# A change to a kernel

A Trainium2 kernel in raw Bass for eight cores. Each change is traced through the code before it is run; then its result is given, and at the end why.

## The inputs

From the reference program:

~~~python
kernel_name = 'mk_recurrent_d1_jaxref_4096_7d1c74'
def setup_inputs(seed: int = 0):
    np.random.seed(seed)
    _w = jnp.asarray
    def _L0_attn_setup():
        import jax, jax.numpy as jnp
        import numpy as np
        from jax import lax
        BLOCK_LEN = 128
        NEG_INF = -1000000000.0
        key = jax.random.key(seed)
        ks = jax.random.split(key, 8)
        N, L, Dm = (2, 8192, 4096)
        W, H, dh = (1024, 16, 64)
        s = lambda fan: 1.0 / np.sqrt(fan)
        return {'inputs': jax.random.normal(ks[0], (N, L, Dm), jnp.float32), 'conv_w': jax.random.normal(ks[1], (3, Dm, 3 * W), jnp.float32) * s(3 * Dm), 'conv_b': jnp.zeros((3 * W,), jnp.float32), 'wq': jax.random.normal(ks[2], (W, H, dh), jnp.float32) * s(W), 'bq': jnp.zeros((H, dh), jnp.float32), 'wk': jax.random.normal(ks[3], (W, H, dh), jnp.float32) * s(W), 'bk': jnp.zeros((H, dh), jnp.float32), 'wv': jax.random.normal(ks[4], (W, H, dh), jnp.float32) * s(W), 'bv': jnp.zeros((H, dh), jnp.float32), 'wo': jax.random.normal(ks[5], (H, dh, W), jnp.float32) * s(H * dh), 'bo': jnp.zeros((W,), jnp.float32), 'proj_w': jax.random.normal(ks[6], (W, Dm), jnp.float32) * s(W), 'proj_b': jnp.zeros((Dm,), jnp.float32)}
    _L0_attn_in = _L0_attn_setup()
    def _L0_ffn_setup():
        import jax, jax.numpy as jnp
        import numpy as np
        K_TOP = 8
        key = jax.random.key(seed)
        k1, k2, k3 = jax.random.split(key, 3)
        B, S, H, E = (4, 4096, 4096, 64)
        hidden_states = jax.random.normal(k1, (B, S, H), dtype=jnp.float32)
        router_weight = jax.random.normal(k2, (E, H), dtype=jnp.float32)
        router_bias = jnp.zeros((E,), dtype=jnp.float32)
        expert_bias = jax.random.normal(k3, (E, H), dtype=jnp.float32) * 0.1
        return {'hidden_states': hidden_states, 'router_weight': router_weight, 'router_bias': router_bias, 'expert_bias': expert_bias}
    _L0_ffn_in = _L0_ffn_setup()
    _d = {
        "L0_attn_inputs": _L0_attn_in["inputs"],
        "L0_attn_conv_w": _L0_attn_in["conv_w"],
        "L0_attn_conv_b": _L0_attn_in["conv_b"],
        "L0_attn_wq": _L0_attn_in["wq"],
        "L0_attn_bq": _L0_attn_in["bq"],
        "L0_attn_wk": _L0_attn_in["wk"],
        "L0_attn_bk": _L0_attn_in["bk"],
        "L0_attn_wv": _L0_attn_in["wv"],
        "L0_attn_bv": _L0_attn_in["bv"],
        "L0_attn_wo": _L0_attn_in["wo"],
        "L0_attn_bo": _L0_attn_in["bo"],
        "L0_attn_proj_w": _L0_attn_in["proj_w"],
        "L0_attn_proj_b": _L0_attn_in["proj_b"],
        "L0_ffn_router_weight": _L0_ffn_in["router_weight"],
        "L0_ffn_router_bias": _L0_ffn_in["router_bias"],
        "L0_ffn_expert_bias": _L0_ffn_in["expert_bias"],
    }
    _x0 = _d["L0_attn_inputs"]
    _d["L0_attn_inputs"] = jax.random.normal(jax.random.fold_in(jax.random.key(seed), 1), (2, 4096, 4096), dtype=_x0.dtype)
    del _x0
    return _d
~~~

## The kernel

This version passes the check below. Parts that the changes do not touch are left out, as marked.

~~~python
import contextlib
import numpy as np
import concourse.bass as bass
import concourse.mybir as mybir
from concourse.bass_utils import run_bass_kernel_spmd
F32 = mybir.dt.float32
BF16 = mybir.dt.bfloat16
AF = mybir.ActivationFunctionType
ALU = mybir.AluOpType
AX = mybir.AxisListType
D = 4096
NCH = 32
EPS = 1e-5
NF = 3
NU = 3
LOOK = 2
UNITS = 8
B_V = 0
B_F = 131072
B_U = B_F + NF * 6144
B_CV = B_U + NU * 4096
CVR = 8
B_KH = B_CV + CVR * 2048
B_TA = B_KH + 16384
B_TB = B_TA + 2048
B_PB = B_TB + 2048
B_PT = B_PB + 2048
B_QR = B_PT + 2048
AL_BYTES = B_QR + 2048
class Sem:
    def __init__(self, es, nc, name):
        self.h = es.enter_context(nc.semaphore(name))
        self.n = 0
class Eng:
    def __init__(self, sem):
        self.sem = sem
        self.ops = []
        self.got = {}
    def wait(self, *toks):
        for t in toks:
            if t is None:
                continue
            s, v = t
            if self.got.get(s.h.name, 0) >= v:
                continue
            self.got[s.h.name] = v
            self.ops.append(lambda e, s=s, v=v: e.wait_ge(s.h, v))
    def do(self, f, *toks, tok=False):
        self.wait(*toks)
        if not tok:
            self.ops.append(f)
            return None
        self.sem.n += 1
        self.ops.append(lambda e: f(e).then_inc(self.sem.h, 1))
        return (self.sem, self.sem.n)
    def dma(self, sem, out, in_, *toks):
        self.wait(*toks)
        sem.n += 16
        self.ops.append(lambda e: e.dma_start(out=out, in_=in_).then_inc(sem.h, 16))
        return (sem, sem.n)
    def run(self, e):
        for f in self.ops:
            f(e)
def build_program():
    nc = bass.Bass("TRN2", target_bir_lowering=False)
    def din(name, shape):
        return nc.dram_tensor(name, shape, F32, kind="ExternalInput").ap()
    d_x = din("x", [8, 128, D])
    d_xe = din("xe", [2, D])
    d_cw = din("cw", [24, 8, 128, 1536])
    d_wq = din("wq", [8, 128, 1024])
    d_wk = din("wk", [8, 128, 1024])
    d_wv = din("wv", [1024, 1024])
    d_wo = din("wo", [1024, 1024])
    d_pw = din("pw", [1024, D])
    d_rw = din("rw", [128, 2048])
    d_eb = din("eb", [64, D])
    d_cb = din("cbT", [128, 24])
    d_bq = din("bqT", [128, 8])
    d_bk = din("bkT", [128, 8])
    d_bv = din("bvT", [128, 8])
    d_bo = din("boT", [128, 8])
    d_pb = din("pb", [32, 128])
    d_rb = din("rbT", [128, 1])
    d_i128 = din("i128", [128, 128])
    d_mask4 = din("mask4", [128, 512])
    d_ones = din("ones2", [64, 128])
    d_out = nc.dram_tensor("out", [8, 128, D], F32, kind="ExternalOutput").ap()
    def dint(name, shape):
        return nc.dram_tensor(name, shape, BF16, kind="Internal").ap()
    d_qh = dint("qhs", [128, 8192])
    d_pt = dint("pts", [16, 128, 1024])
    d_pbs = nc.dram_tensor("pbs", [2, 32, 128], BF16, kind="Internal").ap()
    with contextlib.ExitStack() as es:
        def sb(name, shape, dt):
            return es.enter_context(nc.sbuf_tensor(name, shape, dt))
        t_i128 = sb("tI128", [128, 128], BF16)
        t_i128f = sb("tI128f", [128, 128], F32)
        t_mask4 = sb("tMask4", [128, 512], BF16)
        t_ones = sb("tOnes", [128, 128], BF16)
        t_pb = sb("tPb", [32, 128], F32)
        t_pbh = sb("tPbh", [32, 128], BF16)
        t_pbl = sb("tPbl", [32, 128], BF16)
        t_cbT = sb("tCbT", [128, 24], F32)
        t_bqT = sb("tBqT", [128, 8], F32)
        t_bkT = sb("tBkT", [128, 8], F32)
        t_bvT = sb("tBvT", [128, 8], F32)
        t_boT = sb("tBoT", [128, 8], F32)
        t_rbT = sb("tRbT", [128, 1], F32)
        t_mv = sb("tMv", [128, 18], F32)
        t_sd = sb("tSd", [128, 9], F32)
        t_rh = sb("tRh", [128, 9], F32)
        t_nmh = sb("tNmh", [128, 9], F32)
        t_eps = sb("tEps", [128, 1], F32)
        t_wsum = sb("tWsum", [128, 8], F32)
        t_sc = sb("tSc", [128, 8], F32)
        t_scb = sb("tScb", [128, 8], F32)
        t_wmT = sb("tWmT", [64, 1024], BF16)
        t_edge = sb("tEdge", [128, 64], F32)
        t_nm = sb("tNm", [128, 32], F32)
        t_rs = sb("tRs", [128, 32], F32)
        t_rr = sb("tRr", [128, 32], F32)
        AL = sb("AL", [128, AL_BYTES // 2], BF16)
        PS = es.enter_context(nc.psum_tensor("PS", [128, 4096], F32))
        def bfv(off, cols, parts=128):
            return AL[0:parts, off // 2:off // 2 + cols]
        def f32v(off, cols, parts=128):
            return AL[0:parts, off // 2:off // 2 + 2 * cols].bitcast(F32)
        def bank(b, n=1):
            return PS[:, 512 * b:512 * (b + n)]
        xn = f32v(B_V, 8 * D).rearrange("p (j f) -> p j f", j=8)
        vreg = bfv(B_V, 65536).rearrange("p (j c f) -> p j c f", j=8, c=NCH)
        fsl = [f32v(B_F + 6144 * i, 1536).rearrange("p (t f) -> p t f", t=3) for i in range(NF)]
        fq = [f32v(B_F + 6144 * i, 1024) for i in range(NF)]
        usl = [bfv(B_U + 4096 * i, 2048).rearrange("p (v c f) -> p v c f", v=4, c=4) for i in range(NU)]
        uq = [bfv(B_U + 4096 * i, 1024) for i in range(NU)]
        cvr = [bfv(B_CV + 2048 * i, 1024) for i in range(CVR)]
        kh = bfv(B_KH, 8192).rearrange("p (c t) -> p c t", c=8)
        ta = f32v(B_TA, 512)
        tb = f32v(B_TB, 512)
        xe = f32v(B_F, D, 2)
        rwT = f32v(B_CV, 2048).rearrange("p (c e) -> p c e", c=NCH)
        stats = f32v(B_CV + 8192, 9 * 48)
        esb = [f32v(B_KH + 4160 * i, 516) for i in range(2)]
        osb = [f32v(B_KH + 4160 * i + 2080, 516) for i in range(2)]
        lgT = f32v(B_KH, 512)
        lgt = f32v(B_KH + 4096, 512)
        t8a = f32v(B_KH + 6144, 64)
        nm8 = f32v(B_KH + 6400, 8)
        rs8 = f32v(B_KH + 6432, 8)
        ts8 = f32v(B_KH + 6464, 8)
        def vslice(c0, n):
            return [vreg[:, j, c0:c0 + n, :].rearrange("p c f -> p (c f)") for j in range(8)]
        wvb = [kh[:, c, :] for c in range(8)]
        oT = vslice(0, 4)
        wob = vslice(4, 4)
        ptl = [vreg[:, n // 2, 8 + 4 * (n % 2):12 + 4 * (n % 2), :].rearrange("p c f -> p (c f)")
               for n in range(16)]
        vh = vslice(16, 4)
# ... lines 160 to 166 left out
        pbhl = AL[64:128, B_U // 2:B_U // 2 + D]
        stg = [f32v(B_F + 4096 * i, 1024) for i in range(4)]
        xg = [vreg[:, 4 + i, 8:16, :].rearrange("p c f -> p (c f)").bitcast(F32) for i in range(4)]
        gw = [vreg[:, i, 8:16, :].rearrange("p c f -> p (c f)").bitcast(F32) for i in range(4)]
        sem = {}
        def S(name):
            if name not in sem:
                sem[name] = Sem(es, nc, name)
            return sem[name]
        PE, DV, AC, GP, SY = (Eng(S(n)) for n in ("cPE", "cDV", "cAC", "cGP", "cSY"))
        def mm(out, lhsT, rhs, start, stop, *toks, tok=False, skip=False):
            return PE.do(lambda e: e.matmul(out, lhsT, rhs, start=start, stop=stop,
                                            skip_group_check=skip), *toks, tok=tok)
        def tr(out, in_, ident, *toks, tok=False):
            return PE.do(lambda e: e.transpose(out, in_, ident), *toks, tok=tok)
        def tt(eng, out, a, b, op, *toks, tok=True):
            return eng.do(lambda e: e.tensor_tensor(out, a, b, op), *toks, tok=tok)
        def act(out, in_, func, *toks, bias=0.0, scale=1.0, accum=None, tok=True):
            if accum is None:
                return AC.do(lambda e: e.activation(out, in_, func, bias=bias, scale=scale),
                             *toks, tok=tok)
            return AC.do(lambda e: e.activation(out, in_, func, bias=bias, scale=scale,
                                                accum_out=accum), *toks, tok=tok)
        k_xe = SY.dma(S("sXE"), xe, d_xe)
        k_x = [[SY.dma(S(f"sX{j}{h}"), xn[:, j, 2048 * h:2048 * h + 2048],
                       d_x[j][:, 2048 * h:2048 * h + 2048]) for h in range(2)]
               for j in (0, 4, 1, 5, 2, 6, 3, 7)]
        k_x = [k_x[i] for i in (0, 2, 4, 6, 1, 3, 5, 7)]
        k_rw = SY.dma(S("sRW"), rwT.rearrange("p c e -> p (c e)"), d_rw)
        k_i128f = AC.dma(S("sC0"), t_i128f[:], d_i128)
        for t, d in ((t_cbT, d_cb), (t_bqT, d_bq), (t_bkT, d_bk),
                     (t_bvT, d_bv), (t_boT, d_bo), (t_rbT, d_rb), (t_pb, d_pb)):
            AC.dma(S("sC1"), t[:], d)
        k_c1 = (S("sC1"), S("sC1").n)
        for t, d in ((t_i128[:], d_i128), (t_mask4[:], d_mask4), (t_ones[64:128, :], d_ones)):
            GP.dma(S("sC2"), t, d)
        k_c2 = (S("sC2"), S("sC2").n)
        k_eps = DV.do(lambda e: e.memset(t_eps[:], 4.0 * EPS), tok=True)
        def ln_stats(j, src, rows, loads, c0, c1):
            s0 = 48 * j
            k = None
            for c in range(c0, c1):
                k = DV.do(lambda e, c=c: e.bn_stats(stats[rows, s0 + 6 * c:s0 + 6 * c + 6],
                                                    src[rows, 512 * c:512 * c + 512]),
                          loads[c * len(loads) // 8], tok=(c == 7))
            return k
        def ln_var(j, rows, k):
            s0 = 48 * j
            k = DV.do(lambda e: e.bn_aggr(t_mv[rows, 2 * j:2 * j + 2], stats[rows, s0:s0 + 48]),
                      k, tok=True)
            return act(t_sd[rows, j:j + 1], t_mv[rows, 2 * j + 1:2 * j + 2], AF.Sqrt, k, k_eps,
                       bias=t_eps[rows, :], scale=4.0)
        def ln_coef(j, rows, k):
            k = DV.do(lambda e: e.reciprocal(t_rh[rows, j:j + 1], t_sd[rows, j:j + 1]), k, tok=True)
            return DV.do(lambda e: e.tensor_scalar(t_nmh[rows, j:j + 1], t_mv[rows, 2 * j:2 * j + 1],
                                                   t_rh[rows, j:j + 1], -1.0, ALU.mult, ALU.mult),
                         k, tok=True)
        def ln_apply(j, src, rows, k, n, qs=None):
            w = D // n
            out = []
            for q in range(n) if qs is None else qs:
                sl = src[rows, w * q:w * q + w]
                out.append(act(sl, sl, AF.Identity, k, bias=t_nmh[rows, j:j + 1],
                               scale=t_rh[rows, j:j + 1]))
            return out
        r2 = slice(0, 2)
        k = ln_var(8, r2, ln_stats(8, xe, r2, [k_xe], 0, 8))
        k_xen = ln_apply(8, xe, r2, ln_coef(8, r2, k), 1)[0]
        ed = PS[:, 0:64].rearrange("p (c s) -> p c s", c=NCH)
        for c in range(NCH):
            k_ed = tr(ed[:, c, :], xe[0:2, 128 * c:128 * c + 128], t_i128f[0:2, 0:2],
                      k_xen, k_i128f, tok=(c == NCH - 1))
        all_r = slice(0, 128)
        k_xn = [None] * 8
        k_sd = None
        for i in range(8):
            j = (i % 2) * 4 + i // 2
            ln_stats(j, xn[:, j, :], all_r, k_x[j], 0, 2)
            if i:
                jp = ((i - 1) % 2) * 4 + (i - 1) // 2
                k_xn[jp] = ln_apply(jp, xn[:, jp, :], all_r, ln_coef(jp, all_r, k_sd), 4)
            k_sd = ln_var(j, all_r, ln_stats(j, xn[:, j, :], all_r, k_x[j], 2, 8))
            if i == 1:
                k_edge = act(t_edge[:], PS[:, 0:64], AF.Identity, k_ed)
        k_co7 = ln_coef(7, all_r, k_sd)
        k_xn[7] = ln_apply(7, xn[:, 7, :], all_r, k_co7, 4, [0])
        W_AT = {30: 0, 34: 1, 38: 2, 42: 3, 53: 4, 55: 5, 57: 6, 59: 7}
        stream = []
        ui = []
        nu = 0
        slot = -1000
        for p in range(24):
            for g in range(UNITS):
                if g == 2 and p in (8, 16):
                    stream += [("q" if p == 8 else "k", 0, i) for i in range(UNITS)]
                    slot = 0 if p == 16 else slot
                if slot in W_AT:
                    stream.append(("w", 0, W_AT[slot]))
                stream.append(("conv", p, g))
                slot += 1
        for kind, _, _ in stream:
            ui.append(nu % NU)
            nu += kind != "w"
        f_free = [[k_ed] for _ in range(NF)]
        u_free = [None] * NU
        tb_free = [None]
        u_ready = [None] * len(stream)
        def prep(n):
            if n >= len(stream):
                return
            kind, p, g = stream[n]
            f, u = n % NF, ui[n]
            if kind == "conv":
                k = SY.dma(S(f"sF{f}"), fsl[f].rearrange("p t f -> p (t f)"), d_cw[p, g], *f_free[f])
                us = usl[u].rearrange("p v c f -> p v (c f)")
                k1 = act(us[:, 0::3, :], fsl[f][:, 0::2, :], AF.Copy, k, u_free[u], scale=2.0)
                st = tb
                k2 = tt(DV, st, fsl[f][:, 0, :], fsl[f][:, 2, :], ALU.add, k, tb_free[0])
                tt(DV, us[:, 1, :], st, fsl[f][:, 1, :], ALU.add, k2, u_free[u], tok=False)
                k3 = tt(DV, us[:, 2, :], st, fsl[f][:, 1, :], ALU.subtract)
                f_free[f] = [k1, k3]
                tb_free[0] = k3
                u_ready[n] = [k1, k3]
            elif kind == "w":
                k = SY.dma(S(f"sF{f}"), fq[f], d_wv[128 * g:128 * g + 128, :], *f_free[f])
                rd["wv"] = GP.do(lambda e: e.tensor_copy(wvb[g], fq[f]), k, a[7 if g < 4 else 15]["s0"],
                                 a[7 if g < 4 else 15]["s1"], tok=True)
                f_free[f] = [rd["wv"]]
            else:
                src = d_wq if kind == "q" else d_wk
                k = SY.dma(S(f"sF{f}"), fq[f], src[g], *f_free[f])
                k1 = DV.do(lambda e: e.tensor_copy(uq[u], fq[f]), k, u_free[u], tok=True)
                f_free[f] = [k1]
                u_ready[n] = [k1]
        drip = []
        def dripped(n):
            for _ in range(n):
                if drip:
                    drip.pop(0)()
        p_lg = bank(4)
        bE, bO = bank(6), bank(7)
        k_ecopy = k_ocopy = None
        k_v = [None] * NCH
        k_rt = [None] * NCH
        k_eo = [None] * NCH
        k_pool = [None] * NCH
        eo_free = [[None], [None]]
        k_pass = {}
        rd = {}
        u_next = 0
        def h2(a):
            return a.rearrange("p (h f) -> p h f", h=2)
        b_free = [None] * 4
        k_m = [None] * 4
        def conv0(n, cc):
            _, p, g = stream[n]
            u = ui[n]
            c = 4 * g + cc
            PE.wait(*u_ready[n])
            PE.wait(*k_v[c])
            for v in (1, 2, 0, 3):
                k_m[v] = mm(h2(bank(v)), usl[u][:, v, cc, :], vreg[:, 2 * v:2 * v + 2, c, :],
                            c == 0, c == NCH - 1, tok=(cc == 3 and (v == 3 or g == UNITS - 1)))
            if cc == 3:
                u_free[u] = k_m[3]
        def conv_unit(n):
            _, p, g = stream[n]
            u = ui[n]
            PE.wait(*u_ready[n])
            for v in (1, 2, 0, 3):
                if g == 0:
                    PE.wait(b_free[v])
                for cc in range(4):
                    k_m[v] = mm(h2(bank(v)), usl[u][:, v, cc, :],
                                vreg[:, 2 * v:2 * v + 2, 4 * g + cc, :],
                                g == 0 and cc == 0, g == UNITS - 1 and cc == 3,
                                tok=(cc == 3 and (v == 3 or g == UNITS - 1)))
            u_free[u] = k_m[3]
            return k_m[3]
        PE.wait(k_edge)
        for st_ in range(NCH + 3):
            c = st_
            if c in (1, 2):
                prep(c - 1)
            if c in (3, 4, 5):
                k_xn[7] += ln_apply(7, xn[:, 7, :], all_r, k_co7, 4, [c - 2])
            if c < NCH:
                i = c % 2
                for j in range(4):
                    k = tr(bE[:, 128 * j:128 * j + 128], xn[:, j, 128 * c:128 * c + 128],
                           t_i128f[:], k_xn[j][c // 8], k_ecopy, tok=(j == 3))
                k_te = k
                for j in range(4):
                    k = tr(bO[:, 128 * j:128 * j + 128], xn[:, 4 + j, 128 * c:128 * c + 128],
                           t_i128f[:], k_xn[4 + j][c // 8], k_ocopy, tok=(j == 3))
                k_to = k
                k_ecopy = act(esb[i][:, 0:512], bE, AF.Copy, k_te, *eo_free[i])
                k_ocopy = act(osb[i][:, 1:513], bO, AF.Copy, k_to)
                GP.do(lambda e, i=i, c=c: e.tensor_copy(esb[i][:, 512:513], t_edge[:, 2 * c + 1:2 * c + 2]),
                      k_edge, *eo_free[i])
                k_p = GP.do(lambda e, i=i, c=c: e.tensor_copy(osb[i][:, 0:1], t_edge[:, 2 * c:2 * c + 1]),
                            tok=True)
                E0, E1 = esb[i][:, 0:512], esb[i][:, 1:513]
                O0, O1 = osb[i][:, 0:512], osb[i][:, 1:513]
                def vout(v):
                    return vreg[:, 2 * v:2 * v + 2, c, :]
                tt(DV, vout(1), h2(E0), h2(O1), ALU.add, k_ecopy, k_ocopy, tok=False)
                tt(DV, vout(2), h2(O1), h2(E0), ALU.subtract, tok=False)
                k_v0 = tt(GP, vout(0), h2(O0), h2(O1), ALU.subtract, k_ecopy, k_ocopy, k_p)
                k_v[c] = (tt(DV, vout(3), h2(E0), h2(E1), ALU.subtract, k_p), k_v0)
                k_eo[c] = (k_ecopy, k_ocopy)
            c = st_ - 1
            if 0 <= c < NCH:
                i = c % 2
                mm(p_lg[0:64, :], rwT[:, c, :], esb[i][:, 0:512], c == 0, c == NCH - 1,
                   k_eo[c][0], k_rw, skip=True)
                k_rt[c] = mm(p_lg[64:128, :], rwT[:, c, :], osb[i][:, 1:513], c == 0, c == NCH - 1,
                             k_eo[c][1], tok=True, skip=True)
                eo_free[i] = [*k_v[c], k_rt[c]]
            c = st_ - 3
            if c >= 0:
                if c % 4 == 0:
                    prep(c // 4 + LOOK)
                conv0(c // 4, c % 4)
        n_done = UNITS
        k = act(t_pbh[:], t_pb[:], AF.Copy, k_c1)
        k = tt(DV, t_pbl[:], t_pb[:], t_pbh[:], ALU.subtract, k)
        SY.dma(S("sPB"), d_pbs[0], t_pbh[:], k)
        k_pbs = SY.dma(S("sPB"), d_pbs[1], t_pbl[:])
        k_lgfree = DV.do(lambda e: e.tensor_scalar(lgT, p_lg, 2.0, t_rbT[:], ALU.mult, ALU.add),
                         k_rt[NCH - 1], *k_v[NCH - 1], tok=True)
        lgt3 = lgt.rearrange("p (j f) -> p j f", j=8)
        t8a3 = t8a.rearrange("p (j k) -> p j k", j=8)
        def each(f, n, *toks):
            k = None
            for j in range(n):
                k = DV.do(lambda e, j=j: f(e, j), *toks, tok=(j == n - 1))
            return k
        def router_pe1(pb_):
            k = None
            for j in range(4):
                k = tr(pb_[:, 128 * j:128 * j + 128], lgT[:, 128 * j:128 * j + 128],
                       t_i128f[:], k_lgfree, tok=(j == 3))
            rd["k"] = DV.do(lambda e: e.tensor_copy(
                lgt.rearrange("p (e j f) -> p j e f", e=2, j=4),
                pb_.rearrange("p (j e f) -> p j e f", e=2, j=4)), k, tok=True)
            return rd["k"]
        def r_max():
            rd["k"] = DV.do(lambda e: e.reduce_max(nm8, lgt3, axis=AX.X, negate=True), rd["k"], tok=True)
        def r_sub():
            rd["k"] = each(lambda e, j: e.tensor_scalar(lgt3[:, j, :], lgt3[:, j, :],
                                                        nm8[:, j:j + 1], None, ALU.add), 8, rd["k"])
        def r_exp():
            rd["k"] = act(lgt, lgt, AF.Exp, rd["k"])
        def r_top():
            rd["k"] = each(lambda e, j: e.max(t8a3[:, j, :], lgt3[:, j, :]), 8, rd["k"])
        def r_sum():
            DV.do(lambda e: e.reduce_sum(ts8, t8a3, axis=AX.X), rd["k"])
            k = DV.do(lambda e: e.reduce_sum(rs8, lgt3, axis=AX.X), tok=True)
            rd["k"] = DV.do(lambda e: e.reciprocal(rs8, rs8), k, tok=True)
        def r_keep():
            k = tt(DV, t_wsum[:], ts8, rs8, ALU.mult, rd["k"])
            k = DV.do(lambda e: e.scalar_tensor_tensor(t_sc[:], t_wsum[:], 2.0, t_rh[:, 0:8],
                                                       ALU.mult, ALU.mult), k, tok=True)
            k = tt(DV, t_scb[:], t_sc[:], t_mv[:, 0:16:2], ALU.mult, k)
            rd["sc"] = DV.do(lambda e: e.tensor_scalar(t_scb[:], t_scb[:], -1.0, None, ALU.mult),
                             k, tok=True)
            rd["k"] = each(lambda e, j: e.scalar_tensor_tensor(
                lgt3[:, j, :], lgt3[:, j, :], t8a[:, 8 * j + 7:8 * j + 8], lgt3[:, j, :],
                ALU.is_ge, ALU.mult), 8)
        def r_norm():
            rd["k"] = each(lambda e, j: e.tensor_scalar(lgt3[:, j, :], lgt3[:, j, :],
                                                        rs8[:, j:j + 1], None, ALU.mult), 8, rd["k"])
        def router_pe2(pa, pb_):
            k = None
            for j in range(8):
                dst = (pa, pb_)[j // 4][0:64, 128 * (j % 4):128 * (j % 4) + 128]
                k = tr(dst, lgt3[:, j, :], t_i128f[:], rd["k"], tok=(j % 4 == 3))
                if j % 4 == 3:
                    h = j // 4
                    rd["wm"] = DV.do(lambda e, h=h, b_=(pa, pb_)[h]: e.tensor_copy(
                        t_wmT[:, 512 * h:512 * h + 512], b_[0:64, :]), k, tok=True)
            return rd["wm"]
        cv_tok = {}
        cv_free = [k_rt[NCH - 1]] * CVR
        def b8(z):
            return z.rearrange("p (b t) -> p b t", b=8)
        def eo(z, e):
            return z.rearrange("p (b e t) -> p b e t", b=8, e=2)[:, :, e, :]
        def evac(p):
            i = p % CVR
            ka = act(ta, bank(1), AF.Identity, k_m[1], cv_tok.get(p - 1), bias=t_cbT[:, p:p + 1])
            kb = tt(DV, tb, bank(2), ta, ALU.add, k_m[2], ka, tb_free[0])
            kd = tt(DV, ta, ta, bank(2), ALU.subtract)
            k0 = tt(DV, eo(cvr[i], 0), b8(bank(0)), b8(tb), ALU.add, k_m[0], kb, cv_free[i])
            k3 = tt(DV, eo(cvr[i], 1), b8(ta), b8(bank(3)), ALU.subtract, k_m[3], kd)
            b_free[:] = [k0, ka, kd, k3]
            cv_tok[p] = k3
            tb_free[0] = k0
        def proj_unit(n, kind, g, cv0):
            u = ui[n]
            pr = 4 + 2 * (g % 2)
            PE.wait(*u_ready[n])
            PE.wait(pj_free[g % 2])
            k = None
            for kc in range(8):
                for h in range(2):
                    k = mm(bank(pr + h), uq[u][:, 128 * kc:128 * kc + 128],
                           cvr[(cv0 + kc) % CVR][:, 512 * h:512 * h + 512],
                           kc == 0, kc == 7, cv_tok[cv0 + kc], tok=(kc == 7 and h == 1))
            u_free[u] = k
# ... lines 478 to 488 left out
        def blk2(a, b):
            return a[:, 128 * b:128 * b + 128]
# ... lines 491 to 493 left out
        NHB = 16
# ... lines 495 to 498 left out
        def q_load(n):
            if n < NHB:
                h, b = divmod(n, 8)
                src = d_qh.rearrange("p (c t) -> p c t", c=8)[:, 4 * h:4 * h + 4,
                                                              128 * b:128 * b + 128]
                kq_ld[n] = GP.dma(S(f"sQR{n % 2}"), qr[n % 2], src, k_qsp,
                                  a[n - 2]["s1"] if n >= 2 else None)
        def at_s(n):
            h, b = divmod(n, 8)
            if n == 0:
                PE.wait(k_kh, k_c2)
            else:
                PE.wait(a[n - 1]["nrm"])
            PE.wait(kq_ld[n])
            for par in range(2):
                mm(bS[par], t_i128[:], t_mask4[:], True, False)
# ... lines 515 to 521 left out
        def at_max(n):
            for par in range(2):
                o = 16 * (n % 2) + 4 * par
                a[n][f"max{par}"] = DV.do(lambda e, par=par, o=o: e.reduce_max(
                    t_nm[:, o:o + 4], bS[par].rearrange("p (q t) -> p q t", q=4),
                    axis=AX.X, negate=True), a[n][f"s{par}"], tok=True)
        def at_exp(n, par):
            for q in range(4):
                o = 16 * (n % 2) + 4 * par + q
                z = bS[par][:, 128 * q:128 * q + 128]
                a[n]["exp"] = act(z, z, AF.Exp, a[n][f"max{par}"], bias=t_nm[:, o:o + 1],
                                  accum=t_rs[:, o:o + 1], tok=(q == 3))
        def at_nrm(n):
            o = 16 * (n % 2)
            k = DV.do(lambda e: e.reciprocal(t_rr[:, o:o + 8], t_rs[:, o:o + 8]), a[n]["exp"], tok=True)
            if n >= 1:
                DV.wait(a[n - 1]["t"])
            a[n]["nrm"] = tt(DV, pbf.rearrange("p (q t) -> p q t", q=8),
                             bS2.rearrange("p (q t) -> p q t", q=8),
                             t_rr[:, o:o + 8].unsqueeze(2).to_broadcast([128, 8, 128]), ALU.mult, k)
        def at_t(n):
            PE.wait(a[n]["nrm"])
            if n >= 1:
                PE.wait(a[n - 1]["pts"])
            for z in range(8):
                a[n]["t"] = tr(bT[:, 128 * z:128 * z + 128], pbf[:, 128 * z:128 * z + 128],
                               t_i128[:], tok=(z == 7))
        def at_pts(n):
            if n >= 1:
                AC.wait(a[n - 1]["sp"])
            a[n]["pts"] = act(pts, bT, AF.Copy, a[n]["t"])
            a[n]["sp"] = GP.dma(S("sPS"), d_pt[n], pts, a[n]["pts"])
        def side_pe(slot):
            for n in range(NHB):
                if s_at[n] + 3 == slot:
                    at_t(n)
            for n in range(NHB):
                if s_at[n] == slot:
                    at_s(n)
        def side_rest(slot):
            for n in range(NHB):
                if s_at[n] + 3 == slot:
                    at_pts(n)
                if s_at[n] + 1 == slot:
                    at_exp(n, 1)
                    at_nrm(n)
                if s_at[n] == slot:
                    at_max(n)
                    at_exp(n, 0)
        evac(0)
        k_unit23 = []
        slot = None
        PE.wait(k_lgfree)
        for n in range(UNITS, len(stream)):
            kind, p, g = stream[n]
# ... lines 577 to 610 left out
        def staged(eng, dst, src, *toks):
            i = st_n[0] % 4
            st_n[0] += 1
            rows = slice(0, dst.shape[0])
            k = SY.dma(S(f"sST{i}"), stg[i][rows, :], src, *st_free[i])
            if eng is AC:
                k = act(dst, stg[i][rows, :], AF.Copy, k, *toks)
            else:
                k = eng.do(lambda e: e.tensor_copy(dst, stg[i][rows, :]), k, *toks, tok=True)
            st_free[i] = [k]
            return k
        def stage_pw(eng, i, kc, *toks):
            return staged(eng, pwb[i][kc], d_pw[128 * kc:128 * kc + 128, 1024 * i:1024 * i + 1024], *toks)
# ... lines 624 to 629 left out
        for i in range(2):
            k_pb = SY.dma(S("sPB2"), pbhl[i:i + 1, :],
                          d_pbs[i].rearrange("(o a) b -> o (a b)", o=1), k_pbs, k_z)
        PE.wait(a[NHB - 1]["nrm"], a[NHB - 1]["pts"], rd["wv"])
        vfree = [(), ()]
        k_vh = []
        def values(b):
            pr = 4 + 2 * (b % 2)
            PE.wait(*vfree[b % 2])
            for h in range(2):
                for kc in range(8):
# ... lines 641 to 649 left out
        def at_pv(n):
            h, b = divmod(n, 8)
            dst = bank(h)
            PE.wait(k_pt[n], k_vh[b][h])
            PE.wait(*(b_free if b == 0 else [a[n - 1]["o"]]))
            for q in range(4):
                for par in range(2):
# ... lines 657 to 668 left out
        def wo_group(G):
            PE.wait(a[4 * G + 3]["o"], a[4 * G + 11]["o"], k_wo)
            for c in range(8):
                dst = bank(2 + c % 2)
                PE.wait(w_free[c % 2])
                for kc in range(8):
                    k = mm(dst, wob[kc][:, 128 * c:128 * c + 128], oT[kc][:, 512 * G:512 * G + 512],
# ... lines 676 to 697 left out
        NM = 32
        NX = 4
        def piece(m):
            i, r = divmod(m, 8)
            return r // 2 + 4 * (r % 2), i
# ... lines 703 to 709 left out
        def load(m):
            if m < NM:
                t, i = piece(m)
                w = (o_tok[m - NX],) if m >= NX else (last["pv"],)
                x_tok[m] = SY.dma(S(f"sXG{m % NX}"), xg[m % NX],
                                  d_x[t][:, 1024 * i:1024 * i + 1024], *w)
        def finish(m):
            t, ci = piece(m)
            i = m % 4
            m_tok[m] = tt(DV, gw[i], bank(4 * (m % 2), 2), gw[i], ALU.mult, g_tok[m], s_tok[m])
            o_tok[m] = tt(GP, gw[i], gw[i], xg[i], ALU.add, m_tok[m], x_tok[m])
            load(m + NX)
            w_tok[m] = SY.dma(S(f"sOUT{i}"), d_out[t][:, 1024 * ci:1024 * ci + 1024], gw[i], o_tok[m])
        for m in range(NX):
            load(m)
        PE.wait(last["o"], a[7]["o"], *vfree[0], *vfree[1], k_eb, k_pb)
        DV.wait(last["pv"], rd["sc"])
        for m in range(NM):
            t, ci = piece(m)
            i = m % 4
            sb0 = 4 * (m % 2)
            if m >= 2:
                PE.wait(z_tok[m - 2], m_tok[m - 2])
            PE.wait(*k_ao[0], *k_ao[1], k_pwl[ci])
            for h in range(2):
                c0 = 1024 * ci + 512 * h
# ... lines 736 to 751 left out
        finish(NM - 1)
        SY.wait(*w_tok[NM - 4:])
        with nc.Block() as blk:
            blk.sync(SY.run)
# ... lines 756 to 760 left out
def _prep(inputs):
    f32 = np.float32
    def arr(name):
        return np.asarray(inputs[name], f32)
    def cont(z):
        return np.ascontiguousarray(z)
    x = arr("L0_attn_inputs").reshape(8192, D)
    cw = cont(arr("L0_attn_conv_w").reshape(3, 8, 4, 128, 24, 128).transpose(4, 1, 3, 0, 2, 5)
              .reshape(24, 8, 128, 1536))
    def heads(name):
        return cont(arr(name).reshape(8, 128, 8, 128).transpose(2, 1, 0, 3).reshape(8, 128, 1024))
    pos = np.concatenate([2 * np.arange(64), 2 * np.arange(64) + 1])
    m1 = np.where(pos[None, :] <= pos[:, None], f32(0.0), f32(-1e9)).astype(f32)
    common = dict(
        cw=cw, wq=heads("L0_attn_wq"), wk=heads("L0_attn_wk"),
        wv=cont(arr("L0_attn_wv").reshape(1024, 1024)),
        wo=cont(arr("L0_attn_wo").reshape(1024, 1024)),
        pw=cont(arr("L0_attn_proj_w")),
        rw=cont(arr("L0_ffn_router_weight").reshape(64, 32, 128).transpose(2, 1, 0).reshape(128, 2048)),
        eb=cont(arr("L0_ffn_expert_bias")),
        cbT=cont(arr("L0_attn_conv_b").reshape(24, 128).T),
        bqT=cont(arr("L0_attn_bq").reshape(8, 128).T),
        bkT=cont(arr("L0_attn_bk").reshape(8, 128).T),
        bvT=cont(arr("L0_attn_bv").reshape(8, 128).T),
        boT=cont(arr("L0_attn_bo").reshape(8, 128).T),
        pb=cont(arr("L0_attn_proj_b").reshape(32, 128)),
        rbT=cont(np.tile(arr("L0_ffn_router_bias").reshape(64, 1), (2, 1))),
        i128=np.eye(128, dtype=f32),
        mask4=cont(np.concatenate([m1] * 4, axis=1)),
        ones2=cont(np.repeat((np.arange(64) < 2).astype(f32)[:, None], 128, axis=1)),
    )
    zrow = np.zeros((1, D), f32)
    maps = []
    for c in range(8):
        lo = c * 1024
        xs = x[lo:lo + 1024]
        left = zrow if lo % 4096 == 0 else x[lo - 1:lo]
        right = zrow if (lo + 1024) % 4096 == 0 else x[lo + 1024:lo + 1025]
        m = dict(common)
        m["x"] = cont(np.concatenate([xs[0::2], xs[1::2]], 0).reshape(8, 128, D))
        m["xe"] = cont(np.concatenate([left, right], 0))
        maps.append(m)
    return maps
def kernel(**inputs):
    maps = _prep(inputs)
    nc = build_program()
    res = run_bass_kernel_spmd(nc, maps, core_ids=list(range(8)))
    out = np.empty((8, 1024, D), np.float32)
    for c, r in enumerate(res.results):
        y = np.asarray(r["out"]).reshape(1024, D)
        out[c, 0::2] = y[:512]
        out[c, 1::2] = y[512:]
    return out.reshape(2, 4096, D)
~~~

## The check

Each version is built for the chip and then run in the instruction-level simulator with its race detector on. The run must end, and the outputs must be finite and agree with the reference within bounds. A version can fail by a data race, a semaphore race, a deadlock, NaN or inf, wrong values, a read of memory that it has not written, or a refusal by the build. The simulator fills memory that was never written with NaN and refuses most reads of bytes that still belong to an earlier tile.

## Change 1, to the kernel above

~~~diff
--- before.py
+++ after.py
@@ -66,7 +66,7 @@
     def din(name, shape):
         return nc.dram_tensor(name, shape, F32, kind="ExternalInput").ap()
     d_x = din("x", [8, 128, D])
-    d_xe = din("xe", [2, D])
+    d_xe = din("xe", [4, D])
     d_cw = din("cw", [24, 8, 128, 1536])
     d_wq = din("wq", [8, 128, 1024])
     d_wk = din("wk", [8, 128, 1024])
@@ -116,7 +116,7 @@
         t_sc = sb("tSc", [128, 8], F32)
         t_scb = sb("tScb", [128, 8], F32)
         t_wmT = sb("tWmT", [64, 1024], BF16)
-        t_edge = sb("tEdge", [128, 64], F32)
+        t_edge = sb("tEdge", [128, 128], F32)
         t_nm = sb("tNm", [128, 32], F32)
         t_rs = sb("tRs", [128, 32], F32)
         t_rr = sb("tRr", [128, 32], F32)
@@ -138,11 +138,11 @@
         kh = bfv(B_KH, 8192).rearrange("p (c t) -> p c t", c=8)
         ta = f32v(B_TA, 512)
         tb = f32v(B_TB, 512)
-        xe = f32v(B_F, D, 2)
+        xe = f32v(B_F, D, 4)
         rwT = f32v(B_CV, 2048).rearrange("p (c e) -> p c e", c=NCH)
         stats = f32v(B_CV + 8192, 9 * 48)
-        esb = [f32v(B_KH + 4160 * i, 516) for i in range(2)]
-        osb = [f32v(B_KH + 4160 * i + 2080, 516) for i in range(2)]
+        esb = [f32v(B_KH + 4128 * i, 516).rearrange("p (c f) -> p c f", c=2) for i in range(3)]
+        osb = [f32v(B_KH + 4128 * i + 2064, 516).rearrange("p (c f) -> p c f", c=2) for i in range(3)]
         lgT = f32v(B_KH, 512)
         lgt = f32v(B_KH + 4096, 512)
         t8a = f32v(B_KH + 6144, 64)
@@ -188,11 +188,18 @@
             return AC.do(lambda e: e.activation(out, in_, func, bias=bias, scale=scale,
                                                 accum_out=accum), *toks, tok=tok)
         k_xe = SY.dma(S("sXE"), xe, d_xe)
-        k_x = [[SY.dma(S(f"sX{j}{h}"), xn[:, j, 2048 * h:2048 * h + 2048],
-                       d_x[j][:, 2048 * h:2048 * h + 2048]) for h in range(2)]
-               for j in (0, 4, 1, 5, 2, 6, 3, 7)]
-        k_x = [k_x[i] for i in (0, 2, 4, 6, 1, 3, 5, 7)]
-        k_rw = SY.dma(S("sRW"), rwT.rearrange("p c e -> p (c e)"), d_rw)
+        VP = (3, 1, 2, 0)
+        SLOT = (0, 2, 1, 3, 4, 6, 5, 7)
+        HALF = ((0, 4, 1, 5), (2, 6, 3, 7))
+        def xt(j):
+            return xn[:, SLOT[j], :]
+        k_x = [None] * 8
+        for hf in range(2):
+            for j in HALF[hf]:
+                k_x[j] = [SY.dma(S(f"sX{j}{q}"), xt(j)[:, 2048 * q:2048 * q + 2048],
+                                 d_x[j][:, 2048 * q:2048 * q + 2048]) for q in range(2)]
+            if hf == 0:
+                k_rw = SY.dma(S("sRW"), rwT.rearrange("p c e -> p (c e)"), d_rw)
         k_i128f = AC.dma(S("sC0"), t_i128f[:], d_i128)
         for t, d in ((t_cbT, d_cb), (t_bqT, d_bq), (t_bkT, d_bk),
                      (t_bvT, d_bv), (t_boT, d_bo), (t_rbT, d_rb), (t_pb, d_pb)):
@@ -229,27 +236,31 @@
                 out.append(act(sl, sl, AF.Identity, k, bias=t_nmh[rows, j:j + 1],
                                scale=t_rh[rows, j:j + 1]))
             return out
-        r2 = slice(0, 2)
-        k = ln_var(8, r2, ln_stats(8, xe, r2, [k_xe], 0, 8))
-        k_xen = ln_apply(8, xe, r2, ln_coef(8, r2, k), 1)[0]
-        ed = PS[:, 0:64].rearrange("p (c s) -> p c s", c=NCH)
+        r4 = slice(0, 4)
+        k = ln_var(8, r4, ln_stats(8, xe, r4, [k_xe], 0, 8))
+        k_xen = ln_apply(8, xe, r4, ln_coef(8, r4, k), 1)[0]
+        ed = PS[:, 0:128].rearrange("p (c s) -> p c s", c=NCH)
         for c in range(NCH):
-            k_ed = tr(ed[:, c, :], xe[0:2, 128 * c:128 * c + 128], t_i128f[0:2, 0:2],
+            k_ed = tr(ed[:, c, :], xe[0:4, 128 * c:128 * c + 128], t_i128f[0:4, 0:4],
                       k_xen, k_i128f, tok=(c == NCH - 1))
         all_r = slice(0, 128)
         k_xn = [None] * 8
+        k_co = [None] * 8
         k_sd = None
-        for i in range(8):
-            j = (i % 2) * 4 + i // 2
-            ln_stats(j, xn[:, j, :], all_r, k_x[j], 0, 2)
+        def coef(j):
+            k_co[j] = ln_coef(j, all_r, k_sd)
+        def apply(j, qs):
+            k_xn[j] = (k_xn[j] or []) + ln_apply(j, xt(j), all_r, k_co[j], 4, qs)
+        for i, j in enumerate(HALF[0]):
+            ln_stats(j, xt(j), all_r, k_x[j], 0, 2)
             if i:
-                jp = ((i - 1) % 2) * 4 + (i - 1) // 2
-                k_xn[jp] = ln_apply(jp, xn[:, jp, :], all_r, ln_coef(jp, all_r, k_sd), 4)
-            k_sd = ln_var(j, all_r, ln_stats(j, xn[:, j, :], all_r, k_x[j], 2, 8))
+                coef(HALF[0][i - 1])
+                apply(HALF[0][i - 1], range(4))
+            k_sd = ln_var(j, all_r, ln_stats(j, xt(j), all_r, k_x[j], 2, 8))
             if i == 1:
-                k_edge = act(t_edge[:], PS[:, 0:64], AF.Identity, k_ed)
-        k_co7 = ln_coef(7, all_r, k_sd)
-        k_xn[7] = ln_apply(7, xn[:, 7, :], all_r, k_co7, 4, [0])
+                k_edge = act(t_edge[:], PS[:, 0:128], AF.Identity, k_ed)
+        coef(HALF[0][3])
+        apply(HALF[0][3], [0])
         W_AT = {30: 0, 34: 1, 38: 2, 42: 3, 53: 4, 55: 5, 57: 6, 59: 7}
         stream = []
         ui = []
@@ -304,16 +315,11 @@
                 if drip:
                     drip.pop(0)()
         p_lg = bank(4)
-        bE, bO = bank(6), bank(7)
-        k_ecopy = k_ocopy = None
         k_v = [None] * NCH
-        k_rt = [None] * NCH
-        k_eo = [None] * NCH
-        k_pool = [None] * NCH
-        eo_free = [[None], [None]]
-        k_pass = {}
+        k_rt = None
+        k_eo = [None, None]
+        eo_free = [[], [], []]
         rd = {}
-        u_next = 0
         def h2(a):
             return a.rearrange("p (h f) -> p h f", h=2)
         b_free = [None] * 4
@@ -325,7 +331,7 @@
             PE.wait(*u_ready[n])
             PE.wait(*k_v[c])
             for v in (1, 2, 0, 3):
-                k_m[v] = mm(h2(bank(v)), usl[u][:, v, cc, :], vreg[:, 2 * v:2 * v + 2, c, :],
+                k_m[v] = mm(h2(bank(v)), usl[u][:, v, cc, :], vreg[:, 2 * VP[v]:2 * VP[v] + 2, c, :],
                             c == 0, c == NCH - 1, tok=(cc == 3 and (v == 3 or g == UNITS - 1)))
             if cc == 3:
                 u_free[u] = k_m[3]
@@ -338,63 +344,106 @@
                     PE.wait(b_free[v])
                 for cc in range(4):
                     k_m[v] = mm(h2(bank(v)), usl[u][:, v, cc, :],
-                                vreg[:, 2 * v:2 * v + 2, 4 * g + cc, :],
+                                vreg[:, 2 * VP[v]:2 * VP[v] + 2, 4 * g + cc, :],
                                 g == 0 and cc == 0, g == UNITS - 1 and cc == 3,
                                 tok=(cc == 3 and (v == 3 or g == UNITS - 1)))
             u_free[u] = k_m[3]
             return k_m[3]
+        ring = [[], [], []]
+        rn = 0
+        edge = t_edge[:].rearrange("p (c s) -> p c s", s=4)
+        def stat_step(n):
+            j, c = HALF[1][n // 8], n % 8
+            k = ln_stats(j, xt(j), all_r, k_x[j], c, c + 1)
+            return ln_var(j, all_r, k) if c == 7 else None
+        n_stat = 0
+        items = [(hf, i) for hf in range(2) for i in range(16)]
         PE.wait(k_edge)
-        for st_ in range(NCH + 3):
-            c = st_
-            if c in (1, 2):
-                prep(c - 1)
-            if c in (3, 4, 5):
-                k_xn[7] += ln_apply(7, xn[:, 7, :], all_r, k_co7, 4, [c - 2])
-            if c < NCH:
-                i = c % 2
-                for j in range(4):
-                    k = tr(bE[:, 128 * j:128 * j + 128], xn[:, j, 128 * c:128 * c + 128],
-                           t_i128f[:], k_xn[j][c // 8], k_ecopy, tok=(j == 3))
-                k_te = k
-                for j in range(4):
-                    k = tr(bO[:, 128 * j:128 * j + 128], xn[:, 4 + j, 128 * c:128 * c + 128],
-                           t_i128f[:], k_xn[4 + j][c // 8], k_ocopy, tok=(j == 3))
-                k_to = k
-                k_ecopy = act(esb[i][:, 0:512], bE, AF.Copy, k_te, *eo_free[i])
-                k_ocopy = act(osb[i][:, 1:513], bO, AF.Copy, k_to)
-                GP.do(lambda e, i=i, c=c: e.tensor_copy(esb[i][:, 512:513], t_edge[:, 2 * c + 1:2 * c + 2]),
-                      k_edge, *eo_free[i])
-                k_p = GP.do(lambda e, i=i, c=c: e.tensor_copy(osb[i][:, 0:1], t_edge[:, 2 * c:2 * c + 1]),
-                            tok=True)
-                E0, E1 = esb[i][:, 0:512], esb[i][:, 1:513]
-                O0, O1 = osb[i][:, 0:512], osb[i][:, 1:513]
+        for st_ in range(len(items) + 2):
+            if st_ < len(items):
+                hf, i = items[st_]
+                e = st_ % 3
+                cs = (2 * i, 2 * i + 1)
+                bE, bO = bank(5 + rn % 3), bank(5 + (rn + 1) % 3)
+                PE.wait(*ring[rn % 3])
+                for cc in range(2):
+                    for t in range(2):
+                        j = 2 * hf + t
+                        k_te = tr(bE[:, 256 * cc + 128 * t:256 * cc + 128 * t + 128],
+                                  xt(j)[:, 128 * cs[cc]:128 * cs[cc] + 128], t_i128f[:],
+                                  k_xn[j][cs[cc] // 8], tok=(cc == 1 and t == 1))
+                PE.wait(*ring[(rn + 1) % 3])
+                for cc in range(2):
+                    for t in range(2):
+                        j = 4 + 2 * hf + t
+                        k_to = tr(bO[:, 256 * cc + 128 * t:256 * cc + 128 * t + 128],
+                                  xt(j)[:, 128 * cs[cc]:128 * cs[cc] + 128], t_i128f[:],
+                                  k_xn[j][cs[cc] // 8], tok=(cc == 1 and t == 1))
+                def cc2(z):
+                    return z.rearrange("p (c f) -> p c f", c=2)
                 def vout(v):
-                    return vreg[:, 2 * v:2 * v + 2, c, :]
-                tt(DV, vout(1), h2(E0), h2(O1), ALU.add, k_ecopy, k_ocopy, tok=False)
-                tt(DV, vout(2), h2(O1), h2(E0), ALU.subtract, tok=False)
-                k_v0 = tt(GP, vout(0), h2(O0), h2(O1), ALU.subtract, k_ecopy, k_ocopy, k_p)
-                k_v[c] = (tt(DV, vout(3), h2(E0), h2(E1), ALU.subtract, k_p), k_v0)
-                k_eo[c] = (k_ecopy, k_ocopy)
-            c = st_ - 1
-            if 0 <= c < NCH:
-                i = c % 2
-                mm(p_lg[0:64, :], rwT[:, c, :], esb[i][:, 0:512], c == 0, c == NCH - 1,
-                   k_eo[c][0], k_rw, skip=True)
-                k_rt[c] = mm(p_lg[64:128, :], rwT[:, c, :], osb[i][:, 1:513], c == 0, c == NCH - 1,
-                             k_eo[c][1], tok=True, skip=True)
-                eo_free[i] = [*k_v[c], k_rt[c]]
-            c = st_ - 3
-            if c >= 0:
-                if c % 4 == 0:
-                    prep(c // 4 + LOOK)
-                conv0(c // 4, c % 4)
+                    return vreg[:, 2 * VP[v] + hf, cs[0]:cs[0] + 2, :]
+                E0, E1 = esb[e][:, :, 0:256], esb[e][:, :, 1:257]
+                O0, O1 = osb[e][:, :, 0:256], osb[e][:, :, 1:257]
+                k_ec = act(E0, cc2(bE), AF.Copy, k_te, *eo_free[e])
+                k_oc = act(O1, cc2(bO), AF.Copy, k_to)
+                GP.do(lambda g, e=e, a=cs[0], s=2 * hf + 1: g.tensor_copy(
+                    esb[e][:, :, 256:257], edge[:, a:a + 2, s:s + 1]), k_edge, *eo_free[e])
+                k_p = GP.do(lambda g, e=e, a=cs[0], s=2 * hf: g.tensor_copy(
+                    osb[e][:, :, 0:1], edge[:, a:a + 2, s:s + 1]), tok=True)
+                k_v3 = tt(DV, vout(3), cc2(bE), E1, ALU.subtract, k_ec, k_p)
+                k_v0 = tt(GP, vout(0), O0, O1, ALU.subtract, k_ec, k_oc, k_p)
+                tt(DV, vout(1), E0, cc2(bO), ALU.add, k_oc, tok=False)
+                k_v2 = tt(DV, vout(2), cc2(bO), E0, ALU.subtract)
+                ring[rn % 3] = [k_v3]
+                ring[(rn + 1) % 3] = [k_v2]
+                rn += 2
+                for c in cs:
+                    k_v[c] = (k_v2, k_v0)
+                k_eo[st_ % 2] = (k_ec, k_oc)
+                if hf == 0:
+                    for _ in range(3):
+                        if n_stat < 32:
+                            k = stat_step(n_stat)
+                            k_sd = k or k_sd
+                            if n_stat % 8 == 1 and n_stat > 8:
+                                coef(HALF[1][n_stat // 8 - 1])
+                                apply(HALF[1][n_stat // 8 - 1], [0])
+                            n_stat += 1
+                        elif k_co[HALF[1][3]] is None:
+                            coef(HALF[1][3])
+                            apply(HALF[1][3], [0])
+                    if i in (0, 1, 2):
+                        apply(HALF[0][3], [i + 1])
+                    if i in (12, 14):
+                        prep((i - 12) // 2)
+                elif i < 12:
+                    apply(HALF[1][i % 4], [i // 4 + 1])
+            q = st_ - 1
+            if 0 <= q < len(items):
+                hf, i = items[q]
+                e = q % 3
+                for cc in range(2):
+                    c = 2 * i + cc
+                    mm(p_lg[0:64, 256 * hf:256 * hf + 256], rwT[:, c, :], esb[e][:, cc, 0:256],
+                       c == 0, c == NCH - 1, *k_eo[q % 2], k_rw, skip=True)
+                    k_rt = mm(p_lg[64:128, 256 * hf:256 * hf + 256], rwT[:, c, :], osb[e][:, cc, 1:257],
+                              c == 0, c == NCH - 1, tok=(cc == 1), skip=True)
+                eo_free[e] = [*k_v[2 * i], k_rt]
+            q = st_ - 2
+            if q >= 16:
+                i = items[q][1]
+                if i % 2 == 0:
+                    prep(i // 2 + LOOK)
+                conv0(i // 2, 2 * (i % 2))
+                conv0(i // 2, 2 * (i % 2) + 1)
         n_done = UNITS
         k = act(t_pbh[:], t_pb[:], AF.Copy, k_c1)
         k = tt(DV, t_pbl[:], t_pb[:], t_pbh[:], ALU.subtract, k)
         SY.dma(S("sPB"), d_pbs[0], t_pbh[:], k)
         k_pbs = SY.dma(S("sPB"), d_pbs[1], t_pbl[:])
         k_lgfree = DV.do(lambda e: e.tensor_scalar(lgT, p_lg, 2.0, t_rbT[:], ALU.mult, ALU.add),
-                         k_rt[NCH - 1], *k_v[NCH - 1], tok=True)
+                         k_rt, *k_v[NCH - 1], tok=True)
         lgt3 = lgt.rearrange("p (j f) -> p j f", j=8)
         t8a3 = t8a.rearrange("p (j k) -> p j k", j=8)
         def each(f, n, *toks):
@@ -448,7 +497,7 @@
                         t_wmT[:, 512 * h:512 * h + 512], b_[0:64, :]), k, tok=True)
             return rd["wm"]
         cv_tok = {}
-        cv_free = [k_rt[NCH - 1]] * CVR
+        cv_free = [k_rt] * CVR
         def b8(z):
             return z.rearrange("p (b t) -> p b t", b=8)
         def eo(z, e):
@@ -798,7 +847,7 @@
         right = zrow if (lo + 1024) % 4096 == 0 else x[lo + 1024:lo + 1025]
         m = dict(common)
         m["x"] = cont(np.concatenate([xs[0::2], xs[1::2]], 0).reshape(8, 128, D))
-        m["xe"] = cont(np.concatenate([left, right], 0))
+        m["xe"] = cont(np.concatenate([left, xs[512:513], xs[511:512], right], 0))
         maps.append(m)
     return maps
 def kernel(**inputs):
~~~

### Trace

1. The hunks, in order.
   - `d_xe` grows to 4 rows and `t_edge` to 128 columns. `xe` becomes 4 partitions at B_F.
   - `esb`/`osb` become three pairs, stride 4128, each [128, 2, 258].
   - `VP`, `SLOT`, `HALF` and `xt` remap tiles to slots. The x loads now go to `xt(j)`, in the same tile order, and `k_rw` is moved between the halves.
   - The edge LN and transposes use 4 rows and PS columns 0:128.
   - The stats loop covers only `HALF[0]`; `coef` and `apply` are new.
   - `bE`, `bO`, `k_pool`, `k_pass` and `u_next` are removed from the setup, and `k_rt` becomes a scalar.
   - `conv0` and `conv_unit` read slots `2 * VP[v]`.
   - The main loop has 32 items (half, channel pair), with a ring over banks 5, 6, 7 and late stats for `HALF[1]`.
   - `k_lgfree` and `cv_free` use `k_rt`. `_prep` builds four edge rows.

2. Space. AL is 131072+18432+12288+16384+16384+10240 = 204800 bytes. The other tensors come to about 6268 bytes with the new `t_edge`, plus about 164 of rounding, so roughly 211.2 KB. The Trainium skill gives 224 KiB minus 16 KiB of DMA scratch, which is about 208 KiB. It fits. `xe` takes 16384 bytes of the 18432 at B_F. The third `osb` ends at 2*4128+2064+2064 = 12384, below the 16384 of KH.

3. Do the derived values overwrite live x? `vreg` has 65536/8/32 = 256 bf16 per (j, c), or 512 bytes, exactly the bytes of 128 fp32 columns of xn slot j. Half 0 writes slots `2*VP[v]` = 6, 2, 4, 0 for v = 0..3. `SLOT` puts tiles 0, 1, 4, 5 in 0, 2, 4, 6, all of half 0. Half 1 writes 7, 3, 5, 1, holding tiles 7, 3, 6, 2. Within an item `vout(3)` writes slot 0 (tile 0), read by the bE transposes, and it waits `k_ec`, which waits `k_te`. `vout(1)` (tile 1) and `vout(2)` (tile 4) come after `k_oc`. `vout(0)` on GP (tile 5) waits both. Only the item's own channels are touched, so the overwrite is safe.

4. Do the matmuls read positions in the old order? The slice `2*VP[v]:2*VP[v]+2` gives half 0 then half 1, 512 positions. The transposes place tile t at `256*cc + 128*t`, so each channel has 256 positions in order. The order is the old one.

5. Edge values. Half 0: `osb` column 0 takes s=0, the left row. `esb` column 256 takes s=1, `xs[512]`, which is even position 256. Half 1: s=2 is `xs[511]`, odd position 255; s=3 is the right row. Each matches the neighbour that a shift by one needs. The view "p (c s)" with s=4 matches `ed`. The copies are [128,2,1] to [128,2,1] in SBUF, legal on GP. The identity slice `[0:4, 0:4]` matches 4 input rows.

6. Bank ring. Item 0 (rn=0) uses banks 5, 6; item 1 uses 7, 5; item 2 uses 6, 7; item 3 uses 5, 6; item 31 (rn=62) uses 7, 5. Item 1 writes bank 5 as bO after `PE.wait(*ring[0])`, which is item 0's `k_v3`; that DV op waited `k_ec`, so both readers are finished. A former bO bank is guarded by `k_v2`, the later of its two DV readers, issued after the wait on `k_oc`. Could ACT and DV read one bank together? DV reads bE only after `k_ec` and bO only after `k_oc`, so no. Each DV op has one PSUM input, within the rule of at most one. Banks 5 to 7 have no earlier user, and edge bank 0 is covered by `PE.wait(k_edge)`.

7. Buffer reuse. Item q+3 reuses e. `eo_free[e]` is set at st_=q+1 from `*k_v[2 * i], k_rt`. For q=15 this occurs at st_=16, where only `k_v[0]` and `k_v[1]` have been replaced, so `k_v[30]` is still half 0's. The DV readers end at `k_v2`, the GP reader is `k_v0`, PE's last is `k_rt`. ACT waits before writing E0 and its write of O1 is queued behind; GP waits too. `k_eo[q % 2]` holds the previous item's pair when read.

8. Router accumulation. Bank 4 now holds two successive column groups per partition half. Half 1's c==0 start clears written bits over the whole bank in those quadrants. Does that spoil half 0's sums? Half 0 has finished (item 15 precedes item 16 on PE), and the Trainium skill's PSUM page says only bits are cleared, not data. Half 1 then adds in its own columns, whose bits it sets itself. Sums are intact.

9. Late stats. Three steps per item: item 2 ends with n_stat=9. Item 3 runs n=9: `n_stat % 8 == 1`, so `coef(HALF[1][0])` uses the `k_sd` returned at n=7; n=8 returned None and `k or k_sd` kept it. n=17 and n=25 handle the next two. Item 10 runs 30, 31, then the elif branch handles tile 7. All four quarter-0 applies exist before item 16.
   Quarter q+1 for half 1 is appended in items i = 4q..4q+3 and first read at i = 4(q+1). For i=4, `cs[0] // 8` is 1 and every list has two entries. Tile 5 gets quarters 1 to 3 at items 0, 1, 2, read first at items 4, 8, 12. The in-place applies touch later channels than those overwritten, and come after all stats of their tile through `k_co`.

10. Convolution start. `conv0` runs for q>=16: i=0 gives unit 0, cc 0 and 1; i=1 gives cc 2 and 3; i=15 gives unit 7. `PE.wait(*k_v[c])` sees half 1's tokens, later on DV and GP than half 0's. `prep(0)` and `prep(1)` come at items 12 and 14; then `prep(i // 2 + LOOK)` yields 2..9 as formerly. `prep(3)` reuses u slot 0 after `conv0(0, 3)` has set `u_free[0]`. The prep DMA over `xe` waits `k_ed`, the last edge transpose.

11. Tail. `k_lgfree` writes lgT over the first pair. Its readers, item 30 on e=0, precede item 31's `k_rt`, `k_v2` and `k_v0`, all waited or in DV order. lgt touches pair 1, item 31's, also covered. Later PE work on banks 5 to 7 follows `PE.wait(k_lgfree)`, behind the last DV reads.

12. Names and deadlock. The local `e` is shadowed by lambda parameters or bound as a default, and `g` is the engine in the GP lambdas. Every wait takes a token already issued, so no cycle can form. The final `bE` and `bO` now name banks 7 and 5; whether left-out lines use them is not visible. The statistics stay indexed by tile j, which `t_mv[:, 0:16:2]` and `d_x[t]` expect.

13. Weighing. No printed line shows a missing wait, a wrong index or an illegal operand. The riskiest new access is DV reading bE/bO in a three-bank ring while PE refills; `PE.wait(*ring[rn % 3])` and its twin close it. Overwriting x half by half is closed by `SLOT` and `VP`. A pass is forecast, with some doubt left for the unprinted lines.

Verdict before the run: it passes the check (chance of passing: 88 in 100).

### Result

The version passed the check.

## Why change 1 passed

A near version failed with a data race:

~~~text
RaceCondition: Single-core race (core 0)
WRITE(AL) without proper synchronization with prior op READ(AL) which is PE instruction #38, but this WRITE is only synchronized with PE instructions through #36.
Prior Instruction I-1424 :  PE Matmult out=[dt.float32@PS_set+3200:[[4096, 128], [1, 128]]] in=[dt.float32@tI128f_set:[[128, 128], [1, 128]], dt.float32@AL_set+24576:[[51200, 128], [1, 128]]] start_tensor_calc=True stop_tensor_calc=True is_transpose=True tile_size=(128, 128) tile_position=(0, 0) 
[cut]
~~~

From that version to this one:

~~~diff
--- before.py
+++ after.py
@@ -189,4 +189,5 @@
                                                 accum_out=accum), *toks, tok=tok)
         k_xe = SY.dma(S("sXE"), xe, d_xe)
+        VP = (3, 1, 2, 0)
         SLOT = (0, 2, 1, 3, 4, 6, 5, 7)
         HALF = ((0, 4, 1, 5), (2, 6, 3, 7))
@@ -331,5 +332,5 @@
             PE.wait(*k_v[c])
             for v in (1, 2, 0, 3):
-                k_m[v] = mm(h2(bank(v)), usl[u][:, v, cc, :], vreg[:, 2 * v:2 * v + 2, c, :],
+                k_m[v] = mm(h2(bank(v)), usl[u][:, v, cc, :], vreg[:, 2 * VP[v]:2 * VP[v] + 2, c, :],
                             c == 0, c == NCH - 1, tok=(cc == 3 and (v == 3 or g == UNITS - 1)))
             if cc == 3:
@@ -344,5 +345,5 @@
                 for cc in range(4):
                     k_m[v] = mm(h2(bank(v)), usl[u][:, v, cc, :],
-                                vreg[:, 2 * v:2 * v + 2, 4 * g + cc, :],
+                                vreg[:, 2 * VP[v]:2 * VP[v] + 2, 4 * g + cc, :],
                                 g == 0 and cc == 0, g == UNITS - 1 and cc == 3,
                                 tok=(cc == 3 and (v == 3 or g == UNITS - 1)))
@@ -382,5 +383,5 @@
                     return z.rearrange("p (c f) -> p c f", c=2)
                 def vout(v):
-                    return vreg[:, 2 * v + hf, cs[0]:cs[0] + 2, :]
+                    return vreg[:, 2 * VP[v] + hf, cs[0]:cs[0] + 2, :]
                 E0, E1 = esb[e][:, :, 0:256], esb[e][:, :, 1:257]
                 O0, O1 = osb[e][:, :, 0:256], osb[e][:, :, 1:257]
~~~

The derived values overwrite the normalized x that the PE transposes still read, so every `vout` here must land on tiles whose transposes are covered by what its engine has waited for by then. The tightest is `k_v3 = tt(DV, vout(3), cc2(bE), E1, ALU.subtract, k_ec, k_p)`: `k_ec` follows `k_te`, the bE transposes, and nothing there follows `k_to`.

With `VP = (3, 1, 2, 0)` and `vreg[:, 2 * VP[v] + hf, ...]`, `vout(3)` goes to slots 0 and 1, which hold tiles 0 and 2. Both are read by bE transposes. The odd tile in slot 6 is left to `vout(0)`, which also waits `k_oc`.

The near version used `2 * v + hf`, so `vout(3)` in half 0 wrote slot 6, tile 5, a bO input. The message fits: AL offset 24576 is 6 × 4096 in fp32, so slot 6, channel 0; PS offset 3200 is bank 6 plus 128, the second tile of item 0's bO. PE #38 is 32 edge transposes, four for bE and the second for bO; "through #36" is `k_te`. The message does not name the writer; likely it is item 0's `vout(3)` on DV.

The deciding rule comes from the code and the message: a token covers only the PE instructions up to its own.

On a chip. No chip run of this version is shown, and a pass in the simulator leaves that open.

The trace in hindsight. The forecast was right. Step 3 decided it: it placed `vout(3)` on tile 0 and tied it to `k_ec` and `k_te`, which is what the near version lacked.

Step 2 is false in "about 6268 bytes with the new `t_edge`" and "roughly 211.2 KB": the printed tensors outside AL sum to 6524 bytes, for 211324 before rounding, still below the limit of about 212,800.

Step 13 ranks the bank ring as the riskiest and names the slot mapping second; the near run shows the mapping was the place that broke. Step 12's doubt about left-out users of `bE` and `bO` is settled for the simulator only.

To carry over. When results are written in place over tiles that another engine still reads, map each result to its slot, the slot to its tile, and check that what the writing engine has waited for by then, with this write or earlier, covers that tile's last reader, not just the reader of the operand it computes from.
